# A change to a kernel

A Trainium2 kernel in raw Bass. Each change is traced through the code before it is run; then its result is given, and at the end why.

## The inputs

From the reference program:

~~~python
kernel_name = 'mk_flamingo_gated_d2_seqx_r4_f7f04f'
~~~

The reference program's inputs, by name, type and shape:

~~~text
x: float32 [1, 2048, 256]
ctx_1024: float32 [1, 1601, 256]
mask_BxS2_bf1: bool [1, 1601]
g_xattn: float32 [2]
g_ffn: float32 [2]
L0_xattn_gm: float32 [256]
L0_xattn_bm: float32 [256]
L0_xattn_gl: float32 [256]
L0_xattn_bl: float32 [256]
L0_xattn_Wq: float32 [256, 1024]
L0_xattn_Wk: float32 [256, 1024]
L0_xattn_Wv: float32 [256, 1024]
L0_xattn_Wo: float32 [1024, 256]
L0_ffn_W1: float32 [1024, 256]
L0_ffn_b1: float32 [1024]
L0_ffn_W2: float32 [256, 1024]
L0_ffn_b2: float32 [256]
L0_ffn_scale: float32 []
L1_xattn_Wq: float32 [256, 256]
L1_xattn_bq: float32 [256]
L1_xattn_Wk: float32 [256, 256]
L1_xattn_bk: float32 [256]
L1_xattn_Wv: float32 [256, 256]
L1_xattn_bv: float32 [256]
L1_xattn_Wo: float32 [256, 256]
L1_xattn_bo: float32 [256]
L1_ffn_wqkv: float32 [2, 256, 1536]
L1_ffn_q_scale: float32 [2, 64]
L1_ffn_k_scale: float32 [2, 64]
L1_ffn_wo: float32 [2, 512, 256]
L1_ffn_ln_g: float32 [2, 256]
L1_ffn_ln_b: float32 [2, 256]
L1_ffn_w1: float32 [2, 256, 1364]
L1_ffn_b1: float32 [2, 1364]
L1_ffn_w2: float32 [2, 682, 256]
L1_ffn_b2: float32 [2, 256]
~~~

## The kernel

This version passes the check below. Parts that the changes do not touch are left out, as marked.

~~~python
import numpy as np
import concourse.bass as bass
from concourse import mybir
from contextlib import ExitStack
fp32 = mybir.dt.float32
fp16 = mybir.dt.float16
bf16 = mybir.dt.bfloat16
int32 = mybir.dt.int32
ALU = mybir.AluOpType
ACT = mybir.ActivationFunctionType
AX = mybir.AxisListType
P = 128
S, D = 2048, 256
CTX = 1601
ST = S // P
CT = -(-CTX // P)
CLAST = CTX - (CT - 1) * P
DK = D // P
EPS = 1e-5
BANK = 512
AH, AD = 16, 64
PAIRS = AH // 2
KT = CT + ST
KEYS = KT * P
LAT0 = CT * P
# ... lines 26 to 34 left out
    return engine.scalar_tensor_tensor(out=lo, in0=x, scalar=FF_SCALE, in1=hi, op0=ALU.mult, op1=ALU.subtract)
# ... lines 36 to 54 left out
        self.X = self.sbuf("X", [P, ST, D])
        self.ident = self.sbuf("ident", [P, P])
# ... lines 57 to 60 left out
        self.PS = ctx.enter_context(nc.psum_tensor("PS", [P, 8, BANK], fp32))
    def sbuf(self, name, shape, dtype=fp32):
        return self.ctx.enter_context(self.nc.sbuf_tensor(name, shape, dtype))
    def sem(self, name):
        self.sems[name] = self.free.pop() if self.free else self.ctx.enter_context(self.nc.semaphore(name))
        return self.sems[name]
    def give_back(self, prefix, sp):
        ended = [self.sems.pop(name) for name in list(self.sems) if name.startswith(prefix)]
        for sem in ended:
# ... lines 70 to 165 left out
def score_maxima_dve(nc, m, dve, spans, partial, negated, at, row, scored, reduced, base_s, base_r):
    with dve.Fori(0, ST) as t:
        for s, (c0, n) in enumerate(spans):
# ... lines 169 to 174 left out
            nc.vector.tensor_reduce(out, m.PS[:, -(-n // BANK) - 1, 0:w], AX.X, ALU.max).then_inc(reduced, 1)
# ... lines 176 to 180 left out
        last = nc.vector.tensor_copy(r, m.PS[a:a + 1, 0:4, :].rearrange("p b c -> p (b c)"))
    last.then_inc(reduced, 1)
class LoraStart:
    PAIRED, GROUPS = 8, 3
    def __init__(self, nc, m, w1_d, scale_d, ident_d):
        self.nc, self.w1_d, self.scale_d, self.ident_d = nc, w1_d, scale_d, ident_d
        rows = self.GROUPS * self.PAIRED
# ... lines 188 to 210 left out
def context_attention(nc, m, lora, x_d, ident_d, gates_d, ctx_d, mask_d, valid_d, aux_k_d, aux_q_d, affines_d, wq_d, wk_d, wv_d, wo_d):
    with ExitStack() as own:
        sb = lambda n, s, d=fp32: own.enter_context(nc.sbuf_tensor(f"a_{n}", s, d))
        kv_hi, kv_lo = sb("kv_hi", [P, DK, KEYS], fp16), sb("kv_lo", [P, DK, KEYS], fp16)
# ... lines 215 to 226 left out
        w_hi, w_lo = ([sb(f"w{n}_{part}", [P, DK, P], fp16) for n in "qkv"] for part in ("hi", "lo"))
        W_SCALE = 64.0
        wo = sb("wo", [P, D])
        wo_hi, wo_lo = sb("wo_hi", [P, D], fp16), sb("wo_lo", [P, D], fp16)
        heads_hi, heads_lo = sb("heads_hi", [P, S], fp16), sb("heads_lo", [P, S], fp16)
# ... lines 232 to 235 left out
        squares = [[sb(f"squares{j}{i}", [P, BANK], bf16) for i in range(4)] for j in range(2)]
        head_ones = sb("head_ones", [P, 32], bf16)
        peaks, top, bound = sb("peaks", [P, 3]), sb("top", [1, 3]), sb("bound", [1, 1])
        passed = sb("passed", [1, 2])
        spans = [(0, 4 * BANK), (4 * BANK, KEYS - 4 * BANK)]
        partial, negated = sb("partial", [P, len(spans), 2, ST]), sb("negated", [P, ST])
        first, first_parts = sb("first", [P, D]), sb("first_parts", [P, 2, D], fp16)
        head_stats, head_work = sb("head_stats", [P, 4, 6]), sb("head_work", [P, 8, 4])
        stats = [sb(f"stats{i}", [P, n, 6]) for i, n in enumerate((CT, ST))]
        work = [sb(f"work{i}", [P, 8, n]) for i, n in enumerate((CT, ST))]
        means = [(sb("ctx_mean", [P, CT]), sb("ctx_rstd", [P, CT])), (m.mean, m.rstd)]
        ctx_tile = lambda t: probs[t // 4][:, t % 4 * D:(t % 4 + 1) * D]
        staged = prob_sums
        NKU, NQU, NVU = -(-KEYS // BANK), S // BANK, -(-KT // 4)
        UNITS, NORMS = NKU + NQU + NVU, NKU + NQU
        CHUNKS = S // BANK
        STEPS = CHUNKS * KT
        MIXES = ST // 2
# ... lines 254 to 275 stand in the diff
            return sum(at < n for at in NORM_AT)
        def totals_before(n):
            return sum(at < n for at in TOTAL_AT)
        TAKE_AT = {(c + 1) * KT + 1: c for c in range(CHUNKS - 1)}
        w_loaded, wo_loaded = m.sem("a_w_loaded"), m.sem("a_wo_loaded")
        w_hi_done, w_split = m.sem("a_w_hi"), m.sem("a_w_split")
        projected, split_hi, unit_free = (m.sem(f"a_{n}") for n in ("projected", "hi", "unit_free"))
        scored, exped, applied, summed = (m.sem(f"a_{n}") for n in ("scored", "exped", "applied", "summed"))
        totalled, inverted, block_out = (m.sem(f"a_{n}") for n in ("totalled", "inverted", "block_out"))
        held = m.sem("a_held")
        widened = m.sem("a_widened")
        wo_scaled, wo_hi_done, wo_split = (m.sem(f"a_{n}") for n in ("wo_scaled", "wo_hi", "wo_split"))
        heads_hi_done, heads_split, mix_gate_done = (m.sem(f"a_{n}") for n in ("heads_hi", "heads_split", "mix_gate"))
        last_hi, last_split = m.sem("a_last_hi"), m.sem("a_last_split")
        halved, heads_done = m.sem("a_halved"), m.sem("a_heads_done")
        mixed, added = (m.sem(f"a_{n}") for n in ("mixed", "added"))
        squared, normed, peaked, peaks_turned, topped, bounded = (
# ... lines 293 to 299 stand in the diff
        stats_done, ln_step, root_wanted, root_done = (m.sem(f"a_{n}") for n in ("stats", "ln_step", "root_wanted", "root_done"))
        ln_staged, ln_turned, ln_moved, ln_split = (m.sem(f"a_{n}") for n in ("ln_staged", "ln_turned", "ln_moved", "ln_split"))
        GROUPS = [(0, range(4 * g, min(4 * g + 4, CT)), 4 * g * P) for g in range(-(-CT // 4))]
        CTX_GROUPS = len(GROUPS)
        GROUPS += [(1, range(4 * g, 4 * g + 4), LAT0 + 4 * g * P) for g in range(ST // 4)]
        LN_BANK = 4
        FIRST = [0, 1, 2, 12, 13, 14, 3, 4, 5, 6, 7, 8, 9, 10, 11, 15, 16, 17, 18, 19]
        def groups_for(u):
            if u < NKU:
                end = kcols[u][0] + kcols[u][1]
            elif u < NORMS:
                end = LAT0 + (u - NKU + 1) * BANK
# ... lines 312 to 317 stand in the diff
        with nc.Block() as block:
            @block.sync
            def _(sp):
                def load_w(i):
                    if i:
                        sp.wait_ge(w_split, i * 3)
                    for w, w_d in zip(wqkv, (wq_d, wk_d, wv_d)):
                        sp.dma_start(w[:], w_d[i:i + 1].rearrange("o p k n -> p (o k) n")).then_inc(w_loaded, 16)
                def load_wo(i):
                    if i:
                        sp.wait_ge(wo_split, i)
                    sp.dma_start(wo[:], wo_d[i:i + 1].rearrange("o p n -> p (o n)")).then_inc(wo_loaded, 16)
                sp.dma_start(m.ident[:], ident_d).then_inc(ident_in, 16)
# ... lines 331 to 354 left out
            def _(pool):
                nc.gpsimd.memset(ctx_tile(CT - 1), 0.0).then_inc(tail_cleared, 1)
                nc.gpsimd.memset(ones[:], 1.0)
                nc.gpsimd.memset(head_ones[:], 0.0).then_inc(ones_done, 1)
                pool.wait_ge(ones_done, 1)
                for h in range(2):
                    nc.gpsimd.memset(head_ones[64 * h:64 * h + 64, h:h + 1], 1.0).then_inc(ones_done, 1)
                def split_wo(i):
                    pool.wait_ge(wo_loaded, (i + 1) * 16)
                    if i:
                        pool.wait_ge(mixed, i * MIXES)
                    nc.gpsimd.tensor_scalar(wo[:], wo[:], W_SCALE, None, ALU.mult).then_inc(wo_scaled, 1)
                    pool.wait_ge(wo_scaled, i + 1)
                    take_hi(nc.gpsimd, wo_hi[:], wo[:]).then_inc(wo_hi_done, 1)
                    pool.wait_ge(wo_hi_done, i + 1)
                    take_lo(nc.gpsimd, wo_lo[:], wo[:], wo_hi[:]).then_inc(wo_split, 1)
                def split_heads(i, c):
                    n, cols = i * CHUNKS + c, slice(c * BANK, (c + 1) * BANK)
                    pool.wait_ge(heads_done, n + 1)
                    take_hi(nc.gpsimd, heads_hi[:, cols], heads_outT[:, cols]).then_inc(heads_hi_done, 1)
                    pool.wait_ge(heads_hi_done, n + 1)
                    take_lo(nc.gpsimd, heads_lo[:, cols], heads_outT[:, cols], heads_hi[:, cols]).then_inc(heads_split, 1)
# ... lines 377 to 382 left out
            def _(pe):
                def project(i, u, bank):
                    if u == 0:
                        pe.wait_ge(w_split, (i + 1) * 3)
                    products = [(w_lo, kv_hi), (w_hi, kv_lo), (w_hi, kv_hi)]
                    if u < NORMS:
                        c0, n = kcols[u] if u < NKU else (LAT0 + (u - NKU) * BANK, BANK)
                        for j, (w, kv) in enumerate(products):
                            for k in range(DK):
                                last = nc.tensor.matmul(m.PS[:, bank, 0:n], w[1 if u < NKU else 0][:, k, :], kv[:, k, c0:c0 + n],
                                                        start=(j + k == 0), stop=(j + k == DK + 1))
                    else:
                        t0 = (u - NORMS) * 4
                        for t in range(t0, min(t0 + 4, KT)):
                            for j, (w, kv) in enumerate(products):
                                for k in range(DK):
                                    last = nc.tensor.matmul(m.PS[:, bank, (t - t0) * P:(t - t0 + 1) * P],
# ... lines 400 to 419 stand in the diff
                    pe.wait_ge(sem, value)
                    pe.sem_inc(held, 1)
                def score(i, n, e, guarded):
                    c, s = divmod(n, KT)
                    if n >= 2:
                        hold(exped, i * STEPS + (n - 1))
                    queries = slice(c * BANK, (c + 1) * BANK)
                    products = [(K_hi[e], Q_hi[e]), (K_lo[e], Q_hi[e]), (K_hi[e], Q_lo[e])]
                    if guarded:
                        products.append((aux_k, aux_q))
                    for j, (k, q) in enumerate(products):
                        for g in range(2):
                            for h in range(2):
                                rows, half_keys = slice(64 * h, 64 * h + 64), slice(s * P + 64 * g, s * P + 64 * g + 64)
                                last = nc.tensor.matmul(m.PS[64 * g:64 * g + 64, 2 * (n % 2) + h, :], k[rows, half_keys],
                                                        q[rows, queries], start=(j == 0), stop=(j == len(products) - 1))
                    last.then_inc(scored, 1)
                def apply(i, n, e, first):
# ... lines 438 to 441 left out
                    for h in range(2):
                        for g in range(2):
                            rows = slice(64 * g, 64 * g + 64)
# ... lines 445 to 448 left out
                def total(i, c):
                    pe.wait_ge(summed, i * STEPS + (c + 1) * KT)
                    pe.wait_ge(inverted, (i * CHUNKS + c) * PARTS)
                    for j in range(4):
                        last = nc.tensor.matmul(m.PS[32 * j:32 * j + 32, TOTAL, 0:HALF], ones[:],
                                                prob_sums[c % 2][:, j * HALF:(j + 1) * HALF], start=True, stop=True,
                                                tile_position=(0, 32 * j))
                    last.then_inc(totalled, 1)
                def mix(i, u, bank):
                    if u == 0:
                        pe.wait_ge(wo_split, i + 1)
                    if i == PAIRS - 1 and u >= MIXES - 2:
                        pe.wait_ge(last_split, u - MIXES + 3)
                    else:
                        pe.wait_ge(heads_split, i * CHUNKS + u // 2 + 1)
                    for t in (2 * u, 2 * u + 1):
                        tokens = slice(t * P, (t + 1) * P)
# ... lines 466 to 471 stand in the diff
                        rows = slice(64 * h, 64 * h + 64)
                        base = (i * 2 + h) * MAX_REDUCED
                        for t in range(ST):
                            queries = slice(t * P, (t + 1) * P)
                            for s, (c0, n) in enumerate(spans):
                                pe.wait_ge(max_reduced, base + (t * len(spans) + s))
                                for b in range(-(-n // BANK)):
                                    k0, w = c0 + b * BANK, min(BANK, n - b * BANK)
                                    for j, (q, k) in enumerate(((Q_hi[e], K_hi[e]), (Q_hi[e], K_lo[e]),
                                                                (Q_lo[e], K_hi[e]), (aux_q, aux_k))):
                                        last = nc.tensor.matmul(m.PS[:, b, 0:w], q[rows, queries], k[rows, k0:k0 + w],
                                                                start=(j == 0), stop=(j == 3))
                                last.then_inc(max_scored, 1)
                        pe.wait_ge(max_reduced, base + (ST * len(spans) + 1))
                        for t in range(ST):
                            last = nc.tensor.matmul(m.PS[64 * h:64 * h + 1, t // 4, (t % 4) * P:(t % 4 + 1) * P],
# ... lines 488 to 493 stand in the diff
                    for n in range(STEPS):
                        if n + 2 < STEPS:
                            score(i, n + 2, e, guarded)
                        apply(i, n, e, first)
                        if n == LATE_TOTAL_AT and not first:
# ... lines 499 to 536 stand in the diff
                    bits = pe.value_load(bound[0:1, 0:1].bitcast(int32))
                    pe.wait_ge(unit_free, (i + 1) * UNITS)
                    with pe.If(bits > SAFE_BITS):
                        maxima(i, e)
                        steps(i, e, first, last_pair, True)
                    with pe.Else():
                        nc.tensor.matmul(m.PS[0:1, 0, 0:1], peaks[:, 0:1], m.ident[:, 0:1], start=True,
                                         stop=True).then_inc(max_scored, 2 * MAX_SCORED)
                        steps(i, e, first, last_pair, False)
                def turn_group(G):
# ... lines 547 to 549 left out
                    for k in range(DK):
                        for j in range(len(GROUPS[G][1])):
                            last = nc.tensor.transpose(m.PS[:, LN_BANK + 2 * (G % 2) + k, j * P:(j + 1) * P],
                                                       staged[G % 2][:, j * D + k * P:j * D + (k + 1) * P], m.ident[:])
                    last.then_inc(ln_turned, 1)
                def first_units(units):
                    for u in units:
                        at = FIRST.index(u)
                        pe.wait_ge(ln_split, groups_for(u))
                        if at >= 4:
                            pe.wait_ge(unit_free, at - 3)
                        project(0, u, at % 4)
                def first_norm(g):
                    pe.wait_ge(ln_moved, len(GROUPS))
                    if g:
                        pe.wait_ge(peaked, g)
# ... lines 566 to 591 left out
                pe.wait_ge(bounded, 1)
# ... lines 593 to 595 left out
                for u, bank in enumerate(LAST_MIX_BANKS):
                    if bank == PVB:
                        pe.wait_ge(block_out, PAIRS * CHUNKS)
                    if bank == TOTAL:
                        pe.wait_ge(inverted, PAIRS * CHUNKS * PARTS)
                    mix(PAIRS - 1, u, bank)
            @block.scalar
            def _(act):
                def move_group(G):
# ... lines 605 to 607 left out
                    kind, tiles, c0 = GROUPS[G]
# ... lines 609 to 621 left out
                def take_unit(i, u, e, bank, at=None):
                    act.wait_ge(projected, i * UNITS + ((u if at is None else at) + 1))
                    if u < NKU:
                        c0, n = kcols[u]
                        nc.scalar.activation(K_hi[e][:, c0:c0 + n], m.PS[:, bank, 0:n], ACT.Copy,
                                             scale=1.0 / W_SCALE).then_inc(split_hi, 1)
                    else:
                        c0 = (u - NKU) * BANK
                        nc.scalar.activation(Q_hi[e][:, c0:c0 + BANK], m.PS[:, bank, :], ACT.Copy,
                                             scale=SCALE / W_SCALE).then_inc(split_hi, 1)
                def square(i, u, e):
                    act.wait_ge(split_hi, i * NORMS + (u + 1))
                    g = u // 4
                    if i * 3 + g > 1:
                        act.wait_ge(normed, i * 3 + g - 1)
                    c0, n = kcols[u] if u < NKU else ((u - NKU) * BANK, BANK)
                    hi = K_hi[e] if u < NKU else Q_hi[e]
                    nc.scalar.activation(squares[(3 * e + g) % 2][u % 4][:, 0:n], hi[:, c0:c0 + n], ACT.Square).then_inc(squared, 1)
                def take_half(i, c):
                    act.wait_ge(applied, i * STEPS + (c + 1) * KT)
                    act.wait_ge(block_out, i * CHUNKS + c)
                    nc.scalar.activation(half[:], m.PS[:, PVB, :], ACT.Copy).then_inc(halved, 1)
                def pair(i, e, first, last_pair):
                    for n in range(STEPS):
                        act.wait_ge(scored, i * STEPS + (n + 1))
                        if n >= 4 or not first:
                            act.wait_ge(applied, i * STEPS + (n - 3))
                            act.wait_ge(summed, i * STEPS + (n - 3))
                        b0 = 2 * (n % 2)
                        nc.scalar.activation(probs[n % 4][:], m.PS[:, b0:b0 + 2, :].rearrange("p b c -> p (b c)"),
# ... lines 652 to 666 stand in the diff
                            take_unit(i + 2, u, e, bank)
                nc.scalar.preload_act_table(ACT.Sqrt)
                root(1, 0)
                act.wait_ge(small_in, 32)
                move_group(0)
                move_group(1)
                root(2, 1)
# ... lines 674 to 690 left out
                for j in range(2):
                    cols = slice((CHUNKS - 1) * BANK + j * 2 * P, (CHUNKS - 1) * BANK + (j + 1) * 2 * P)
                    act.wait_ge(heads_done, PAIRS * CHUNKS + j)
                    nc.scalar.activation(heads_hi[:, cols], heads_outT[:, cols], ACT.Copy).then_inc(last_hi, 1)
# ... lines 695 to 700 left out
            def _(dve):
# ... lines 702 to 752 left out
                def split_group(G):
                    dve.wait_ge(ln_moved, G + 1)
                    _, tiles, c0 = GROUPS[G]
# ... lines 756 to 760 left out
                def split_weight(i, j):
# ... lines 762 to 764 left out
                    if j % 2 == 0:
                        nc.vector.tensor_scalar(w_hi[w][:], wqkv[w][:], W_SCALE, None, ALU.mult).then_inc(w_hi_done, 1)
# ... lines 767 to 777 left out
                def take_unit(i, u, e, bank, at=None):
                    if u < NORMS:
                        dve.wait_ge(split_hi, i * NORMS + (u + 1))
                    else:
                        dve.wait_ge(projected, i * UNITS + ((u if at is None else at) + 1))
                    if u < NKU:
                        c0, n = kcols[u]
                        last = nc.vector.scalar_tensor_tensor(
                            out=K_lo[e][:, c0:c0 + n], in0=m.PS[:, bank, 0:n], scalar=1.0 / W_SCALE,
                            in1=K_hi[e][:, c0:c0 + n], op0=ALU.mult, op1=ALU.subtract)
                    elif u < NORMS:
                        c0 = (u - NKU) * BANK
                        last = nc.vector.scalar_tensor_tensor(
                            out=Q_lo[e][:, c0:c0 + BANK], in0=m.PS[:, bank, :], scalar=SCALE / W_SCALE,
                            in1=Q_hi[e][:, c0:c0 + BANK], op0=ALU.mult, op1=ALU.subtract)
                    else:
                        t0 = (u - NORMS) * 4
                        n = min(4, KT - t0)
                        last = nc.vector.tensor_tensor(
                            V[e][:, t0:t0 + n, :], m.PS[:, bank, 0:n * P].rearrange("p (t c) -> p t c", c=P),
                            valid_w[:, t0:t0 + n].unsqueeze(2).to_broadcast([P, n, P]), ALU.mult)
# ... lines 799 to 808 stand in the diff
                                                   in1=top[:, 2:3], op0=ALU.max, op1=ALU.mult).then_inc(bounded, 1)
                def take_heads(i, c):
                    dve.wait_ge(halved, i * CHUNKS + (c + 1))
                    if i:
                        dve.wait_ge(heads_split, (i - 1) * CHUNKS + c + 1)
                    nc.vector.tensor_tensor(heads_outT[:, c * BANK:(c + 1) * BANK], m.PS[:, PVB + 1, :], half[:],
                                            ALU.add).then_inc(block_out, 1)
                def invert(i, c, j):
                    if j < PARTS:
                        dve.wait_ge(totalled, i * CHUNKS + (c + 1))
                        part = slice(j * P, (j + 1) * P)
                        nc.vector.reciprocal(inverse[:, part], m.PS[:, TOTAL, part]).then_inc(inverted, 1)
                        return
                    if j == PARTS:
                        widen(i, c)
                        return
                    dve.wait_ge(widened, (i * CHUNKS + (c + 1)) * WIDENED)
                    dve.wait_ge(block_out, i * CHUNKS + (c + 1))
                    heads = heads_outT[:, c * BANK:(c + 1) * BANK]
                    nc.vector.tensor_tensor(heads, heads, inverse[:], ALU.mult).then_inc(heads_done, 1)
                def widen(i, c):
                    n = (i * CHUNKS + c) * WIDENED
                    dve.wait_ge(inverted, (i * CHUNKS + (c + 1)) * PARTS)
                    for h in range(2):
                        even, odd = slice(64 * h, 64 * h + 32), slice(64 * h + 32, 64 * h + 64)
                        for rows in (even, odd):
                            nc.vector.tensor_copy(inverse[rows, HALF:BANK], inverse[odd, 0:HALF]).then_inc(widened, 1)
# ... lines 836 to 839 left out
                def scale_half(j):
                    part = slice(j * 2 * P, (j + 1) * 2 * P)
                    dve.wait_ge(widened, PAIRS * CHUNKS * WIDENED)
                    dve.wait_ge(block_out, PAIRS * CHUNKS)
                    cols = slice((CHUNKS - 1) * BANK + j * 2 * P, (CHUNKS - 1) * BANK + (j + 1) * 2 * P)
                    heads = heads_outT[:, cols]
                    nc.vector.tensor_tensor(heads, heads, inverse[:, part], ALU.mult).then_inc(heads_done, 1)
                    dve.wait_ge(last_hi, j + 1)
                    take_lo(nc.vector, heads_lo[:, cols], heads, heads_hi[:, cols]).then_inc(last_split, 1)
                def add(i, u, bank):
                    dve.wait_ge(mixed, i * MIXES + (u + 1))
                    x = m.X[:, 2 * u:2 * u + 2, :].rearrange("p t d -> p (t d)")
                    nc.vector.scalar_tensor_tensor(out=x, in0=m.PS[:, bank, :], scalar=mix_gate[:], in1=x,
                                                   op0=ALU.mult, op1=ALU.add).then_inc(added, 1)
                def accumulate(i, n):
                    c, s = divmod(n, KT)
                    sums, new = prob_sums[c % 2][:], probs[n % 4][:]
                    dve.wait_ge(exped, i * STEPS + (n + 1))
# ... lines 858 to 860 left out
                    dve.wait_ge(summed, i * STEPS + n)
# ... lines 862 to 866 left out
                def pair(i, e, first, last_pair):
# ... lines 868 to 876 left out
                        dve.wait_ge(max_reduced, i * (2 * MAX_REDUCED))
                        nc.vector.memset(passed[:, 0:1], 0.0).then_inc(max_cleared, 1)
                        nc.vector.memset(passed[:, 1:2], 0.0).then_inc(max_reduced, 2 * MAX_REDUCED)
                    for n in range(STEPS):
                        accumulate(i, n)
                        if n in TAKE_AT:
                            take_heads(i, TAKE_AT[n])
# ... lines 884 to 901 stand in the diff
                        if n - 2 == TURN_AT and not last_pair:
                            bound_of(i + 1)
                        if first and 0 <= n - FIRST_SPLIT_AT < 6:
                            split_weight(i + 1, n - FIRST_SPLIT_AT)
                        if i + 2 < PAIRS and 0 <= n - SPLIT_AT < 6:
                            split_weight(i + 2, n - SPLIT_AT)
                    take_heads(i, CHUNKS - 1)
# ... lines 909 to 967 left out
                dve.wait_ge(bounded, 1)
# ... lines 969 to 973 left out
                def measure_first():
                    dve.wait_ge(added, (PAIRS - 1) * MIXES + 2)
# ... lines 976 to 1007 left out
def lora_ffn(nc, m, lora, b1_d, w2_d, b2_d, prefetch):
# ... lines 1009 to 1011 left out
    with ExitStack() as own:
# ... lines 1013 to 1029 left out
        up, acted, down, biased, added = (m.sem(f"b_{n}") for n in ("up", "acted", "down", "biased", "added"))
        w_hi, w_split, y_hi, y_split, hid_hi, hidden_split = (
            m.sem(f"b_{n}") for n in ("w_hi", "w_split", "y_hi", "y_split", "hid_hi", "hidden_split"))
        LN_BANKS, DOWN = (4, 6, 6, 6), 4
        with nc.Block() as block:
# ... lines 1035 to 1042 left out
            def _(pool):
                for t in range(HT):
                    cols = slice(t * P, (t + 1) * P)
                    pool.wait_ge(w_hi, 2 if t < HT // 2 else 4)
                    take_lo(nc.gpsimd, W1_lo[:, :, cols], W1T[:, :, cols], W1_hi[:, :, cols]).then_inc(w_split, 1)
                pool.wait_ge(w_hi, 5)
                take_lo(nc.gpsimd, W2_lo[:], W2T[:], W2_hi[:]).then_inc(w_split, 1)
            @block.tensor
            def _(pe):
# ... lines 1052 to 1076 left out
                def raise_tiles(c, tiles):
                    pe.wait_ge(y_split, c + 1)
                    for t in tiles:
# ... lines 1080 to 1084 left out
                        for k in range(DK):
                            cols, tokens = slice(t * P, (t + 1) * P), slice(c * BANK, (c + 1) * BANK)
# ... lines 1087 to 1117 left out
            def _(act):
# ... lines 1119 to 1125 left out
                def take_w1_hi(j):
                    act.wait_ge(updated, j + 1)
                    k, half = UPDATES[j] // 2, UPDATES[j] % 2
                    cols = slice(half * BANK, (half + 1) * BANK)
                    nc.scalar.activation(W1_hi[:, k, cols], W1T[:, k, cols], ACT.Copy).then_inc(w_hi, 1)
# ... lines 1131 to 1153 left out
                nc.scalar.activation(W2_hi[:], W2T[:], ACT.Copy).then_inc(w_hi, 1)
# ... lines 1155 to 1162 left out
            def _(dve):
# ... lines 1164 to 1168 left out
                def statistics():
                    for t in range(REST):
                        nc.vector.bn_stats(stats[:, t, :], m.X[:, KNOWN + t, :]).then_inc(stats_done, 1)
# ... lines 1172 to 1228 left out
                def output(c):
                    for u in range(2):
                        dve.wait_ge(down, c * 2 + (u + 1))
                        if c:
                            dve.wait_ge(added, c * 2)
# ... lines 1234 to 1236 left out
                    for u in range(2):
                        dve.wait_ge(biased, c * 2 + (u + 1))
                        x = m.X[:, c * 4 + 2 * u:c * 4 + 2 * u + 2, :].rearrange("p t d -> p (t d)")
                        nc.vector.scalar_tensor_tensor(out=x, in0=out_b[u][:], scalar=m.gate[:, 2:3], in1=x,
                                                       op0=ALU.mult, op1=ALU.add).then_inc(added, 1)
# ... lines 1242 to 1272 left out
LH, LD = 8, 64
INNER = LH * LD
class ProjectionWeights:
# ... lines 1276 to 1283 left out
    def split(self, pool, raw, l):
        nc, s, n = self.nc, self.s, len(self.PIECES)
        pool.wait_ge(s["w_in"], 16 * (l + 1))
        for k, cols in self.PIECES:
            x = raw[:, k, cols]
            nc.gpsimd.tensor_scalar(x, x, FF_SCALE, None, ALU.mult).then_inc(s["qkv_scaled"], 1)
        for i, (k, cols) in enumerate(self.PIECES):
            pool.wait_ge(s["qkv_scaled"], l * n + i + 1)
            take_hi(nc.gpsimd, self.hi[:, k, cols], raw[:, k, cols]).then_inc(s["qkv_hi"], 1)
        for i, (k, cols) in enumerate(self.PIECES):
            pool.wait_ge(s["qkv_hi"], l * n + i + 1)
            take_lo(nc.gpsimd, self.lo[:, k, cols], raw[:, k, cols], self.hi[:, k, cols]).then_inc(s["qkv_split"], 1)
def add_projected(nc, m, name, src, w, bias, gate):
    with ExitStack() as own:
# ... lines 1298 to 1300 left out
        turned, moved, mixed, bias_gated, biased, added = (m.sem(f"{name}_{n}") for n in
# ... lines 1302 to 1388 left out
def narrow_attention(nc, m, ci, rows_d, wo_d, bo_d, q_parts, k_parts, pw):
    SCALE = CH_D ** -0.5
    with ExitStack() as own:
# ... lines 1392 to 1395 left out
        with ExitStack() as inner:
# ... lines 1397 to 1415 left out
            with ExitStack() as proj:
                sp_ = lambda n, s, d=fp32: proj.enter_context(nc.sbuf_tensor(f"c_{n}", s, d))
# ... lines 1418 to 1420 left out
                squares = [sp_("q_squares", [P, 2, S], bf16), sp_("k_squares", [P, 2, CTX], bf16)]
                head_ones = sp_("head_ones", [P, 2, 32], bf16)
                peaks, top = sp_("peaks", [P, 2]), sp_("top", [1, 2])
# ... lines 1424 to 1426 left out
                projected, acted, squared, low_done = (m.sem(f"c_{n}") for n in ("projected", "acted", "squared", "low"))
                v_projected, v_taken = m.sem("c_v_projected"), m.sem("c_v_taken")
                normed, peaked, peaks_turned, topped = (
# ... lines 1430 to 1435 left out
                K_UNITS = [(1, j, c0, min(BANK, CTX - c0)) for j in range(2) for c0 in range(0, CTX, BANK)]
                Q_UNITS = [(0, j, c0, BANK) for c0 in range(0, S, BANK) for j in range(2)]
                units = K_UNITS + Q_UNITS
                NK, NU, NV = len(K_UNITS), len(units), -(-CT // 2)
                RING, TURN_BANK, LENGTHS_AT = 4, 4, 2
                with nc.Block() as block:
# ... lines 1442 to 1470 left out
                    def _(pe):
                        def project(us):
                            for u in us:
                                qk, j, c0, n = units[u]
                                if qk == 0:
                                    pe.wait_ge(x_moved, c0 // BANK + 1)
                                    pe.wait_ge(wq_scaled, 1)
                                if u >= RING:
                                    pe.wait_ge(low_done, u - RING + 1)
                                src = cT if qk else xT
                                for k in range(DK):
                                    last = nc.tensor.matmul(m.PS[:, u % RING, 0:n], w[:, qk, k, j * P:(j + 1) * P],
                                                            src[:, k, c0:c0 + n], start=(k == 0), stop=(k == DK - 1))
                                last.then_inc(projected, 1)
# ... lines 1485 to 1493 left out
                        def lengths():
# ... lines 1495 to 1497 left out
                            for qk, n in ((1, CTX), (0, S)):
                                for c in range(4):
                                    c0 = min(c * BANK, n - BANK)
                                    for j in range(2):
                                        last = nc.tensor.matmul(
                                            m.PS[32 * c:32 * c + 32, 7 - qk, :], head_ones[:, j, :],
                                            squares[qk][:, j, c0:c0 + BANK], start=(j == 0), stop=(j == 1),
                                            tile_position=(0, 32 * c))
                            last.then_inc(normed, 1)
                        def values(v):
# ... lines 1508 to 1512 left out
                            for t in range(2 * v, min(2 * v + 2, CT)):
                                rows = P if t < CT - 1 else CLAST
# ... lines 1515 to 1538 left out
                    def _(act):
                        def take(us):
                            for u in us:
                                qk, j, c0, n = units[u]
# ... lines 1543 to 1866 left out
        squares = sb("squares", [P, 16, LD])
# ... lines 1868 to 1874 left out
        minus_max, sums, inverse = sb("minus_max", [P, LH]), sb("sums", [P, LH]), sb("inverse", [P, LH])
# ... lines 1876 to 1915 left out
                def project(bank, w, c):
                    cols = slice(c * BANK, (c + 1) * BANK)
                    hi, lo = zw_hi[w % Z_RING], zw_lo[w % Z_RING]
                    for k in range(DK):
                        last = split_matmul(nc, bank, (hi[:, k, :], lo[:, k, :]), (qkv[0][:, k, cols], qkv[1][:, k, cols]),
                                            k == 0, k == DK - 1)
                    return last
# ... lines 1923 to 1946 left out
                def mix(w):
                    after(pe, "normed", base + w + 1)
                    for c in range(4):
                        last = nc.tensor.matmul(m.PS[:, V_BANK, 0:D], heads_outT[:, c, :], wo[:, c, :],
                                                start=(c == 0), stop=(c == 3))
                    last.then_inc(s["mixed"], 1)
# ... lines 1953 to 2054 left out
                def square(w):
                    after(act, "qk_projected", base + w + 1)
                    after(act, "summed", base + w)
                    nc.scalar.activation(squares[:].rearrange("p h d -> p (h d)"),
                                         m.PS[:, qk_bank(w):qk_bank(w) + 2, :].rearrange("p b c -> p (b c)"),
                                         ACT.Square).then_inc(s["squared"], 1)
# ... lines 2061 to 2349 left out
        nc, bank = self.nc, self.m.PS[:, self.SHIFT_BANKS[c], :]
# ... lines 2351 to 2356 left out
        first = 1 if c == 0 else 0
# ... lines 2358 to 2669 left out
    rows = lambda w, n: w.reshape(n, P, -1).transpose(1, 0, 2)
# ... lines 2671 to 2717 left out
~~~

## The check

Each version is built for the chip and then run in the instruction-level simulator with its race detector on. The run must end, and the outputs must be finite and agree with the reference within bounds. A version can fail by a data race, a semaphore race, a deadlock, NaN or inf, wrong values, a read of memory that it has not written, or a refusal by the build. The simulator fills memory that was never written with NaN and refuses most reads of bytes that still belong to an earlier tile.

## Change 1, to the kernel above

~~~diff
--- before.py
+++ after.py
@@ -254,22 +254,30 @@
         SCALE = AD ** -0.5
         PVB, TOTAL, UNIT = 4, 6, 7
         PARTS, HALF = 2, BANK // 2
-        MIX_AT = {12: (0, 1), 15: (2, 3), 18: (4, 5), 21: (6, 7)}
-        UNIT_AT = {28: (2, 3), 39: (4,), 44: (5, 6), 57: (7, 8), 67: (9,), 72: (10, 11), 78: (12,), 82: (13,),
-                   86: (14, 15), 95: (16, 17), 100: (18, 19)}
+        MIX_AT = {12: (0, 1), 16: (2, 3), 20: (4, 5), 24: (6, 7)}
+        ROWS_AT = {28: (2, 3), 40: (4, 5), 46: (6, 7), 52: (8, 9), 58: (10, 11)}
+        VALUES_AT = {70: (12, 13), 75: (14, 15), 80: (16, 17), 85: (18, 19)}
+        UNIT_AT = {**ROWS_AT, **VALUES_AT}
+        TAKEN_AT = {**{n + 3: units for n, units in ROWS_AT.items()}, **{n + 2: units for n, units in VALUES_AT.items()}}
+        SQUARED_AT = {n + 5: units for n, units in ROWS_AT.items()}
+        ADDED_AT = {n + 3: units for n, units in MIX_AT.items()}
         EARLY, EARLY_AT = (0, 1), 12
-        NORM_AT = {39: 0, 67: 1, 78: 2}
-        TURN_AT = 82
+        TURN_AT = 97
         SPLIT_AT, FIRST_SPLIT_AT = 104, 2
-        LATE_TOTAL_AT, TOTAL_AT = 3, {33: 0, 62: 1, 91: 2}
+        LATE_TOTAL_AT, TOTAL_AT = 3, {36: 0, 66: 1, 92: 2}
+        NORM_AT = TOTAL_AT
         INVERT_AT = {n + 1 + j: (c, j) for n, c in TOTAL_AT.items() for j in range(PARTS + 2)}
         INVERT_AT.update({LATE_TOTAL_AT + 1 + j: (CHUNKS - 1, j) for j in range(PARTS + 2)})
         WIDENED = 6
         LAST_MIX_BANKS = (0, 1, 2, 3, UNIT, PVB, PVB + 1, TOTAL)
-        def units_at(i, n):
-            if n == EARLY_AT and i == 0:
+        def taken_at(i, n):
+            if n == EARLY_AT + 2 and i == 0:
                 return EARLY
-            return UNIT_AT.get(n, ()) if i + 1 < PAIRS else ()
+            return TAKEN_AT.get(n, ()) if i + 1 < PAIRS else ()
+        def squared_at(i, n):
+            if n == EARLY_AT + 4 and i == 0:
+                return EARLY
+            return SQUARED_AT.get(n, ()) if i + 1 < PAIRS else ()
         def units_before(n):
             return len(EARLY) + sum(len(units) for at, units in UNIT_AT.items() if at < n)
         def norms_before(n):
@@ -293,7 +301,8 @@
             m.sem(f"a_{n}") for n in ("squared", "normed", "peaked", "peaks_turned", "topped", "bounded"))
         max_scored, max_reduced, max_cleared = (m.sem(f"a_{n}") for n in ("max_scored", "max_reduced", "max_cleared"))
         MAX_SCORED, MAX_REDUCED = ST * len(spans) + 1, ST * len(spans) + 2
-        kcols = [(u * BANK, min(BANK, KEYS - u * BANK)) for u in range(NKU)]
+        KUNIT = KEYS // NKU
+        kcols = [(u * KUNIT, KUNIT) for u in range(NKU)]
         ident_in, gate_in, small_in, masks_in, aux_in = (m.sem(f"a_{n}") for n in ("ident_in", "gate_in", "small_in", "masks_in", "aux_in"))
         ctx_in, x_in = [m.sem(f"a_ctx_in{i}") for i in range(4)], [m.sem(f"a_x_in{i}") for i in range(2)]
         tail_cleared, ones_done, gate_done, aux_done = (m.sem(f"a_{n}") for n in ("tail_cleared", "ones_done", "gate_done", "aux_done"))
@@ -312,6 +321,8 @@
             else:
                 end = min(KEYS, (u - NORMS + 1) * BANK)
             return -(-end // BANK) if end <= LAT0 else CTX_GROUPS + -(-(end - LAT0) // BANK)
+        def unit_columns(u):
+            return kcols[u] if u < NKU else ((u - NKU) * BANK, BANK)
         def pairs(engine, pair):
             for i in range(PAIRS):
                 pair(i, i % 2, i == 0, i == PAIRS - 1)
@@ -400,20 +411,33 @@
                                                             kv[:, k, t * P:(t + 1) * P], w[2][:, k, :],
                                                             start=(j + k == 0), stop=(j + k == DK + 1))
                     last.then_inc(projected, 1)
+                def project_rows(us, phase):
+                    products = [(w_lo, kv_hi), (w_hi, kv_lo), (w_hi, kv_hi)]
+                    for j, (w, kv) in enumerate(products):
+                        for k in range(DK):
+                            for c in range(2):
+                                for r in range(2):
+                                    rows, cols, at = slice(64 * r, 64 * r + 64), slice(64 * c, 64 * c + 64), (r + phase) % 2
+                                    u, bank = us[at], (UNIT, TOTAL)[at]
+                                    c0, n = unit_columns(u)
+                                    c0 += 0 if u < NKU else LAT0
+                                    last = nc.tensor.matmul(m.PS[cols, bank, 0:n], w[1 if u < NKU else 0][rows, k, cols],
+                                                            kv[rows, k, c0:c0 + n], start=(phase == 0 and j + k == 0),
+                                                            stop=(phase == 1 and j + k == DK + 1))
+                    if phase == 1:
+                        last.then_inc(projected, 2)
                 def norm(i, g, e):
                     pe.wait_ge(squared, i * NORMS + 4 * (g + 1))
                     for j in range(4):
-                        u = 4 * g + j
-                        n = kcols[u][1] if u < NKU else BANK
-                        for r in range(BANK // n):
-                            last = nc.tensor.matmul(m.PS[32 * j:32 * j + 32, TOTAL, r * n:(r + 1) * n], head_ones[:],
-                                                    squares[(3 * e + g) % 2][j][:, 0:n], start=True, stop=True,
-                                                    tile_position=(0, 32 * j))
+                        n = unit_columns(4 * g + j)[1]
+                        last = nc.tensor.matmul(m.PS[32 * j:32 * j + 32, UNIT, 0:n], head_ones[:],
+                                                squares[(3 * e + g) % 2][j][:, 0:n], start=True, stop=True,
+                                                tile_position=(0, 32 * j))
                     last.then_inc(normed, 1)
                 def turn_peaks(i):
                     pe.wait_ge(peaked, (i + 1) * 3)
                     for c in range(3):
-                        last = nc.tensor.matmul(m.PS[0:1, TOTAL, c * P:(c + 1) * P], peaks[:, c:c + 1], m.ident[:],
+                        last = nc.tensor.matmul(m.PS[0:1, UNIT, c * P:(c + 1) * P], peaks[:, c:c + 1], m.ident[:],
                                                 start=True, stop=True)
                     last.then_inc(peaks_turned, 1)
                 def hold(sem, value):
@@ -466,6 +490,26 @@
                         last = split_matmul(nc, m.PS[:, bank, (t % 2) * D:(t % 2 + 1) * D],
                                             (heads_hi[:, tokens], heads_lo[:, tokens]), (wo_hi[:], wo_lo[:]), True, True)
                     last.then_inc(mixed, 1)
+                def mix_rows(i, us, phase):
+                    if phase == 0:
+                        if us[0] == 0:
+                            pe.wait_ge(wo_split, i + 1)
+                        else:
+                            pe.wait_ge(added, i * MIXES + us[0])
+                        pe.wait_ge(heads_split, i * CHUNKS + us[0] // 2 + 1)
+                    for t in range(2):
+                        for j, (heads, w) in enumerate([(heads_lo, wo_hi), (heads_hi, wo_lo), (heads_hi, wo_hi)]):
+                            for c in range(2):
+                                for r in range(2):
+                                    rows, at = slice(64 * r, 64 * r + 64), (r + phase) % 2
+                                    u, bank = us[at], (UNIT, TOTAL)[at]
+                                    t0 = (2 * u + t) * P + 64 * c
+                                    last = nc.tensor.matmul(m.PS[64 * c:64 * c + 64, bank, t * D:(t + 1) * D],
+                                                            heads[rows, t0:t0 + 64], w[rows, :],
+                                                            start=(phase == 0 and t == 0 and j == 0),
+                                                            stop=(phase == 1 and j == 2), skip_group_check=True)
+                    if phase == 1:
+                        last.then_inc(mixed, 2)
                 def maxima(i, e):
                     pe.wait_ge(max_cleared, i + 1)
                     for h in range(2):
@@ -488,6 +532,13 @@
                                                     negated[:, t:t + 1], m.ident[:], start=True, stop=True)
                         last.then_inc(max_scored, 1)
                     hold(max_reduced, (i + 1) * (2 * MAX_REDUCED))
+                def both_free(i, n):
+                    pe.wait_ge(added, i * MIXES)
+                    pe.wait_ge(unit_free, (i + 1) * UNITS + units_before(n))
+                    pe.wait_ge(peaked, (i + 1) * 3 + norms_before(n))
+                    pe.wait_ge(inverted, (i * CHUNKS + totals_before(n)) * PARTS)
+                    if n > TURN_AT:
+                        pe.wait_ge(bounded, i + 2)
                 def steps(i, e, first, last_pair, guarded):
                     score(i, 0, e, guarded)
                     score(i, 1, e, guarded)
@@ -499,38 +550,30 @@
                             if not last_pair:
                                 pe.wait_ge(unit_free, (i + 1) * UNITS + len(EARLY))
                             total(i - 1, CHUNKS - 1)
-                        if n in MIX_AT and not first:
-                            for u, bank in zip(MIX_AT[n], (UNIT, TOTAL)):
-                                if u > 1:
-                                    pe.wait_ge(added, (i - 1) * MIXES + u - 1)
-                                mix(i - 1, u, bank)
-                        for u, bank in zip(units_at(i, n), (UNIT, TOTAL)):
-                            if u not in EARLY:
-                                pe.wait_ge(unit_free, (i + 1) * UNITS + units_before(n))
-                                pe.wait_ge(added, i * MIXES)
-                            if bank == TOTAL and n > min(TOTAL_AT):
-                                pe.wait_ge(inverted, (i * CHUNKS + totals_before(n)) * PARTS)
-                                pe.wait_ge(peaked, (i + 1) * 3 + norms_before(n))
-                                if n > TURN_AT:
-                                    pe.wait_ge(bounded, i + 2)
-                            project(i + 1, u, bank)
-                        if n in NORM_AT and not last_pair:
-                            pe.wait_ge(unit_free, (i + 1) * UNITS + units_before(n))
-                            pe.wait_ge(peaked, (i + 1) * 3 + NORM_AT[n])
-                            pe.wait_ge(inverted, (i * CHUNKS + totals_before(n)) * PARTS)
-                            norm(i + 1, NORM_AT[n], 1 - e)
+                        for phase in range(2):
+                            if n - phase in MIX_AT and not first:
+                                mix_rows(i - 1, MIX_AT[n - phase], phase)
+                            if n - phase in ROWS_AT and not last_pair:
+                                if phase == 0:
+                                    both_free(i, n)
+                                project_rows(ROWS_AT[n - phase], phase)
+                        if n == EARLY_AT and first:
+                            for u, bank in zip(EARLY, (UNIT, TOTAL)):
+                                project(i + 1, u, bank)
+                        if n in VALUES_AT and not last_pair:
+                            both_free(i, n)
+                            for u, bank in zip(VALUES_AT[n], (UNIT, TOTAL)):
+                                project(i + 1, u, bank)
+                        if n in TOTAL_AT:
+                            if not last_pair:
+                                both_free(i, n)
+                                norm(i + 1, NORM_AT[n], 1 - e)
+                            pe.wait_ge(added, i * MIXES)
+                            total(i, TOTAL_AT[n])
                         if n == TURN_AT and not last_pair:
                             turn_peaks(i + 1)
-                        if n in TOTAL_AT:
-                            if not last_pair:
-                                pe.wait_ge(unit_free, (i + 1) * UNITS + units_before(n))
-                                pe.wait_ge(peaked, (i + 1) * 3 + norms_before(n))
-                                if n > TURN_AT:
-                                    pe.wait_ge(bounded, i + 2)
-                            pe.wait_ge(added, i * MIXES)
-                            total(i, TOTAL_AT[n])
                     if i + 2 < PAIRS:
-                        pe.wait_ge(unit_free, (i + 2) * UNITS)
+                        both_free(i, STEPS)
                         for u, bank in zip(EARLY, (UNIT, TOTAL)):
                             project(i + 2, u, bank)
                 def pair(i, e, first, last_pair):
@@ -652,15 +695,14 @@
                                              ACT.Exp).then_inc(exped, 1)
                         if n in TAKE_AT:
                             take_half(i, TAKE_AT[n])
-                        for u, bank in zip(units_at(i, n - 2), (UNIT, TOTAL)):
+                        for u, bank in zip(taken_at(i, n), (UNIT, TOTAL)):
                             if u < NORMS:
                                 take_unit(i + 1, u, 1 - e, bank)
                         if n == 0 and not first and not last_pair:
                             for u in EARLY:
                                 square(i + 1, u, 1 - e)
-                        for u in units_at(i, n - 4):
-                            if u < NORMS:
-                                square(i + 1, u, 1 - e)
+                        for u in squared_at(i, n):
+                            square(i + 1, u, 1 - e)
                     take_half(i, CHUNKS - 1)
                     if i + 2 < PAIRS:
                         for u, bank in zip(EARLY, (UNIT, TOTAL)):
@@ -799,10 +841,11 @@
                     last.then_inc(unit_free, 1)
                 def peak(i, g):
                     dve.wait_ge(normed, i * 3 + (g + 1))
-                    nc.vector.tensor_reduce(peaks[:, g:g + 1], m.PS[:, TOTAL, :], AX.X, ALU.max).then_inc(peaked, 1)
+                    n = unit_columns(4 * g)[1]
+                    nc.vector.tensor_reduce(peaks[:, g:g + 1], m.PS[:, UNIT, 0:n], AX.X, ALU.max).then_inc(peaked, 1)
                 def bound_of(i):
                     dve.wait_ge(peaks_turned, i + 1)
-                    nc.vector.tensor_reduce(top[:], m.PS[0:1, TOTAL, 0:3 * P].rearrange("p (c n) -> p c n", n=P),
+                    nc.vector.tensor_reduce(top[:], m.PS[0:1, UNIT, 0:3 * P].rearrange("p (c n) -> p c n", n=P),
                                             AX.X, ALU.max).then_inc(topped, 1)
                     dve.wait_ge(topped, i + 1)
                     nc.vector.scalar_tensor_tensor(out=bound[:], in0=top[:, 0:1], scalar=top[:, 1:2],
@@ -884,18 +927,16 @@
                         if n in INVERT_AT:
                             c, j = INVERT_AT[n]
                             if c < CHUNKS - 1:
-                                if c == 2 and j == 0 and not last_pair:
-                                    dve.wait_ge(bounded, i + 2)
                                 invert(i, c, j)
                             elif not first:
                                 invert(i - 1, c, j)
                         if n == 0 and not first and not last_pair:
                             for u, bank in zip(EARLY, (UNIT, TOTAL)):
                                 take_unit(i + 1, u, 1 - e, bank)
-                        if n - 2 in MIX_AT and not first:
-                            for u, bank in zip(MIX_AT[n - 2], (UNIT, TOTAL)):
+                        if n in ADDED_AT and not first:
+                            for u, bank in zip(ADDED_AT[n], (UNIT, TOTAL)):
                                 add(i - 1, u, bank)
-                        for u, bank in zip(units_at(i, n - 2), (UNIT, TOTAL)):
+                        for u, bank in zip(taken_at(i, n), (UNIT, TOTAL)):
                             take_unit(i + 1, u, 1 - e, bank)
                         if n - 2 in NORM_AT and not last_pair:
                             peak(i + 1, NORM_AT[n - 2])
~~~

### Trace

1. Constants: CT=13, KT=29, KEYS=3712, LAT0=1664, NKU=8, NORMS=12, UNITS=20, STEPS=116, MIXES=8, UNIT=bank 7, TOTAL=bank 6. Hunks:
- Schedules: MIX_AT 12/16/20/24, ROWS_AT 28/40/46/52/58, VALUES_AT 70/75/80/85, TOTAL_AT=NORM_AT 36/66/92, TURN_AT 97; new TAKEN_AT, SQUARED_AT, ADDED_AT.
- `kcols`: eight units of 464 columns.
- `unit_columns`: new helper.
- `project_rows`: 64×64 tiles into banks 7 and 6, `projected` +2; `norm` and `turn_peaks` move to bank 7.
- `mix_rows`: tiled mix into banks 7 and 6, `mixed` +2.
- `both_free`: waits on `added`, `unit_free`, `peaked`, `inverted`, `bounded`.
- PE `steps`: rewritten around these.
- ACT: `taken_at`, `squared_at`.
- DVE: `peak` and `bound_of` read bank 7, `peak` over `0:n`.
- DVE: the `bounded` wait before `invert` goes; adds follow ADDED_AT.

2. Columns. 8×464=3712, so the keys are covered. `groups_for` ends at 464, 928, 1392, 1856, 2320, 2784, 3248, 3712 give 1, 2, 3, 5, 6, 7, 8, 8, the same values as the old ends. `norm` writes `0:464` for g=0,1 and `0:512` for g=2 on all four quadrants. `peak` reads `unit_columns(4 * g)[1]`, which is 464, 464, 512. No unwritten column is read.

3. `project_rows` values. Phase 0: r=0 gives `us[0]` contraction rows 0–63 in bank 7, r=1 gives `us[1]` rows 64–127 in bank 6. Phase 1 swaps, so each unit gets both halves. The stationary `w[rows, k, cols]` and moving `kv[rows, k, …]` share a start partition, and the output sits on partitions `cols`. Pairs (6,7) are keys and (8,9) are queries with `c0 += LAT0`. `start` is set once per bank and 64-partition half. Phases run at 28/29, 40/41, 46/47, 52/53, 58/59, and no other `start=True` matmul hits banks 6 or 7 between the two phases of a pair.

4. `mix_rows` written-bits. Does t=1, which never has `start`, add onto stale data? The Trainium skill, "PSUM — Partial Sum Buffer", states that a first matmul clears the bits of the whole bank on the quadrants it writes, and that a later group on disjoint columns then overwrites. t=0, j=0 starts each bank for c=0 and c=1; t=1 uses columns 256–511 and overwrites at j=0. Tokens `(2u+t)*128+64c` land on partitions 64c, the layout `add` reads. What `skip_group_check` turns off is not printed.

5. Counts. `projected` per pair: 1+1 early, 5×2 rows, 8×1 values = 20, in unit order 0..19. A wait for `u+1` at an odd value is met by exactly one +2 increment. `mixed` is 4×2=8 per pair. `unit_free`, `split_hi` and `squared` still count in unit order.

6. Mix waits in pair i≥1. At n=12, `heads_split` (i−1)·4+1 covers token tiles 0–3. Bank 7's early take is covered by `unit_free` at n=3. Bank 6's late reciprocals run at DVE steps 4 and 5. PE's `hold(exped, …)` at n=12 needs exp 12, which waited `summed` for DVE step 8, behind them on a FIFO queue. n=16, 20, 24 wait `added` +2, +4, +6, produced at 15, 19, 23. The adds at 27 give i·8, needed at n=28. DVE step 27 needs exp 27, whose score PE issued at step 25, and `mixed` from phase 1, also issued at step 25, so no cycle forms.

7. `both_free` by hand, offsets above the pair's base:
- n=28: `unit_free` +2.
- n=36: +4, taken at 31; `norm` wants `squared` +4, given at 33.
- n=40: `peaked` +1 (step 38), `inverted` +2 (37, 38).
- n=46, 52, 58: +6, +8, +10, taken at 43, 49, 55.
- n=66: +12 (61); `squared` +8 (51).
- n=70: `peaked` +2 (68), `inverted` +4 (67, 68).
- n=75, 80, 85, 92: +14, +16, +18, +20 (72, 77, 82, 87); `squared` +12 (63).
- n=97: `turn_peaks` waits `peaked` (i+2)·3, from step 94, the last reader of bank 7.
- n=116: `inverted` +6, `bounded` i+2 from step 99.
Every producer stands at an earlier step, and each reader of banks 6 and 7 is covered before the next write.

8. Squares ring. Units 8–11 (g=2) reuse g=0's buffer and wait `normed` base+1, given at 36. g=1 at 45 waits for the previous pair's g=2, which has the same parity. The early squares wait for the previous g=1. All three overwrites are ordered.

9. Removed waits. The DVE `bounded` wait guarded nothing on bank 6 that PE's own `bounded` wait before `total` did not, and `bound_of` now reads bank 7. In the last pair `total` keeps `added` 56 and its own `inverted` wait. In pair 0 the early projections at n=12 follow `pe.wait_ge(bounded, 1)`, and `first_norm` waits `ln_moved` for all 8 groups before writing bank 7. The body of `split_group` is left out. `prob_sums[c % 2]` is read at 36, 66, 92, 3 and next refilled at 58, 87, 116, 29. `heads_hi` is rewritten only after `heads_done`, which follows the total at 36 and so the mixes.

10. ACT and DVE on one bank: the DVE `take_unit` waits `split_hi` for its own unit, so DVE reads bank 7 while ACT has moved to bank 6. These are different banks.

11. Row tiles. Within a phase, r=0 and r=1 write different banks. Across phases bank 7 is written by row tile 0 at step n and by row tile 1 at step n+1. The PSUM page warns that different row tiles must not reach one bank at once and leaves the ordering to software. Is there a semaphore? Phase 0 increments nothing, and the `hold(exped, n+2)` in `score(n+3)` traces back to `score(n+1)`, issued before phase 0. No semaphore edge exists. Between the phases stand at least 12 score matmuls on all four 64×64 tile positions, plus `apply`. The Trainium skill, "TensorE: Matmul & The Clock Gate", states that matmuls start and end in program order and that a weight load overlaps in-flight matmuls only on a different row group; it also mentions a background weight buffer. By the first statement the score loads on each row group follow phase 0's matmuls there, and phase 1 starts later still. How the race detector counts this, the Trainium skill does not say.

12. Plain waits before tiles. `score` uses `hold`, while `both_free` and `mix_rows` use bare `wait_ge`. The r=1 write to bank 6 follows the first matmul in start order, so it stands behind the `inverted` wait. The skill describes weight loads passing matmuls, not passing an earlier waiting load, which leaves a small doubt on the read of `heads_lo[64:128]`.

13. Weighing. Counts, coverage, written-bits and wait chains close with printed lines, and no certain fault appears. The riskiest new access is phase 1's write by the opposite row tile into banks 7 and 6, separated only by `score(i, n + 2, e, guarded)` and `apply` on the same tile positions. A reported bank race there is the leading alternative, and a builder refusal of a group spanning two row tiles comes second. The forecast is a pass, with moderate confidence.

Verdict before the run: it passes the check (chance of passing: 57 in 100).

### Result

The version failed with a data race.

~~~text
PsumBankConflict: PSUM bank conflict (core 0): PE WRITE(PS) and the earlier PE WRITE(PS) both use PSUM bank 6, partitions 0-31, and nothing orders them: the earlier instruction is PE instruction #842 and engine PE is only synchronized with PE instructions through #820. PSUM collision: two Tensor Engine matmuls from different row tiles (stationary operands at SBUF partitions 64 and 0, tiling mode 64x64) write the same PSUM bank quadrant (partitions 0-63 and 0-63) without ordering. The PE array runs different row tiles of one tiling mode concurrently; on trn2 this is NRT error 1004 (PSUM_COLLISION) at 4 or more fp32 columns per matmul and silently wrong sums at 1-2 columns.
Prior Instruction I-5792 :  PE Matmult out=[dt.float32@PS_set+3072:[[4096, 64], [1, 464]]] in=[dt.float16@a_kv_hi_set+480240:[[7424, 64], [1, 464]], dt.float16@a_wk_hi_set+16512:[[256, 64], [1, 64]]] start_tensor_calc=False stop_tensor_calc=False tile_size=(64, 64) tile_position=(64, 0) 
Current Instruction I-5817 :  PE Matmult out=[dt.float32@PS_set+3072:[[4096, 64], [1, 464]]] in=[dt.float16@a_kv_hi_set+1392:[[7424, 64], [1, 464]], dt.float16@a_wk_lo_set:[[256, 64], [1, 64]]] start_tensor_calc=False stop_tensor_calc=False tile_size=(64, 64) tile_position=(0, 0) 
~~~

## Trying a fix

Step 11 found it. Bank 6: I-5792, row tile 64, is phase 0; I-5817, row tile 0, opens phase 1, offset 1392 = 3·464, unit 3. PE is synchronized only through #820, not #842. Both `project_rows` and `mix_rows` need a completion semaphore between phases.

~~~diff
--- before.py
+++ after.py
@@ -292,4 +292,5 @@
         totalled, inverted, block_out = (m.sem(f"a_{n}") for n in ("totalled", "inverted", "block_out"))
         held = m.sem("a_held")
+        crossed = m.sem("a_crossed")
         widened = m.sem("a_widened")
         wo_scaled, wo_hi_done, wo_split = (m.sem(f"a_{n}") for n in ("wo_scaled", "wo_hi", "wo_split"))
@@ -412,5 +413,7 @@
                                                             start=(j + k == 0), stop=(j + k == DK + 1))
                     last.then_inc(projected, 1)
-                def project_rows(us, phase):
+                def project_rows(i, us, phase):
+                    if phase == 1:
+                        hold(crossed, i * (len(ROWS_AT) + len(MIX_AT)) + us[0] // 2)
                     products = [(w_lo, kv_hi), (w_hi, kv_lo), (w_hi, kv_hi)]
                     for j, (w, kv) in enumerate(products):
@@ -427,4 +430,6 @@
                     if phase == 1:
                         last.then_inc(projected, 2)
+                    else:
+                        last.then_inc(crossed, 1)
                 def norm(i, g, e):
                     pe.wait_ge(squared, i * NORMS + 4 * (g + 1))
@@ -492,4 +497,6 @@
                     last.then_inc(mixed, 1)
                 def mix_rows(i, us, phase):
+                    if phase == 1:
+                        hold(crossed, i * (len(ROWS_AT) + len(MIX_AT)) + len(ROWS_AT) + us[0] // 2 + 1)
                     if phase == 0:
                         if us[0] == 0:
@@ -511,4 +518,6 @@
                     if phase == 1:
                         last.then_inc(mixed, 2)
+                    else:
+                        last.then_inc(crossed, 1)
                 def maxima(i, e):
                     pe.wait_ge(max_cleared, i + 1)
@@ -557,5 +566,5 @@
                                 if phase == 0:
                                     both_free(i, n)
-                                project_rows(ROWS_AT[n - phase], phase)
+                                project_rows(i, ROWS_AT[n - phase], phase)
                         if n == EARLY_AT and first:
                             for u, bank in zip(EARLY, (UNIT, TOTAL)):
~~~

Each phase 1 now waits for its own phase 0 to complete. Pair 0 counts 1 to 5, pair 1 mixes 6 to 9, its rows 10 to 14; the last pair's mixes end at 67. The increments are issued earlier by the same engine, so no cycle forms. One more semaphore is used. Untested faults may still show in `mix_rows` or in the bare waits before tiled matmuls; a pass remains likelier. Chance of passing: 77 in 100.

The patched version passed the check.

The run confirms that waiting on `crossed` before each phase 1 clears the report, and no second fault shows; it was not run on a chip. The patch cures the fault and gives up only the chance of phase 1 overlapping phase 0. The hunk in `mix_rows` was not tested alone. One number is wrong: "the last pair's mixes end at 67" should be 63, from 6·9 + 5 + 3 + 1; the code's formula is right.

## Why change 1 failed

The Trainium skill, "PSUM — Partial Sum Buffer", states that different row tiles may not use one bank at once and that software must synchronize them. The old `project` used the whole array; `score` gives each row tile its own bank, `2 * (n % 2) + h`. On a chip an overlap of 464 columns raises error 1004; whether the two phases do overlap there, with the score matmuls between them, was not measured.

The trace in hindsight. Step 11 reached the place and wrote "No semaphore edge exists", then closed it with "the score loads on each row group follow phase 0's matmuls there, and phase 1 starts later still". It assumed that intervening matmuls make phase 0 finish before phase 1 starts. Program order of starts and of ends does not say that a later matmul starts after an earlier one has ended. The load argument rests on the second statement cited, not "the first", and the background weight buffer that the step itself mentioned weakens it. The missing semaphore edge, set against the page's demand for software synchronization, already gave a bank conflict. Step 13 ranked it only as the alternative. The counts of steps 2 and 5 to 8 recount correctly. The bare `wait_ge` lines doubted in step 12 remain in the patched version, which passed.

To carry over. When a change lets two different row tiles of one TensorE tiling mode write one PSUM bank and quadrant in turn, look for an increment on the first tile's last matmul, or on a later matmul, and a wait that follows from it, directly or through another engine, or for an explicit drain on TensorE, before the second tile's first. Matmuls queued in between are not that synchronization.
